# A change to a kernel

A Trainium2 kernel in raw Bass. Each change is traced through the code before it is run; then its result is given, and at the end why.

## The inputs

The reference program's inputs, by name, type and shape:

~~~text
L0_attn_hidden_states: float32 [8, 512, 128]
L0_attn_norm_w: float32 [128]
L0_attn_in_proj_w: float32 [128, 5152]
L0_attn_conv_w: float32 [3072, 4]
L0_attn_conv_b: float32 [3072]
L0_attn_dt_bias: float32 [32]
L0_attn_A_log: float32 [32]
L0_attn_D: float32 [32]
L0_attn_gate_norm_w: float32 [2048]
L0_attn_out_proj_w: float32 [2048, 128]
L0_ffn_ln1_g: float32 [128]
L0_ffn_ln1_b: float32 [128]
L0_ffn_w1: float32 [512, 128]
L0_ffn_b1: float32 [512]
L0_ffn_ln2_g: float32 [512]
L0_ffn_ln2_b: float32 [512]
L0_ffn_w2: float32 [128, 512]
L0_ffn_b2: float32 [128]
~~~

## The kernel

This version passes the check below. Parts that the changes do not touch are left out, as marked.

~~~python
from contextlib import ExitStack
import concourse.bass as bass
from concourse import mybir
F32 = mybir.dt.float32
F32R = mybir.dt.float32r
BF16 = mybir.dt.bfloat16
ALU = mybir.AluOpType
ACT = mybir.ActivationFunctionType
AX_X = mybir.AxisListType.X
P = 128
NB, S, DM = 8, 512, 128
H, HP, G, NS, KW = 32, 64, 8, 64, 4
DI = H * HP
CH = S // P
NCH = NB * CH
UNITS, R = G // 2, 4
SLOTS = UNITS * R
TILES = 10
CONVS = 6
HID = 512
HT = HID // P
EPS = 1e-5
Z0, X0, B0, C0, DT0 = 0, DI, 2 * DI, 2 * DI + G * NS, 2 * DI + 2 * G * NS
DPROJ = DT0 + H
PLAN = [[2, 3], [0, 1], [4], [5]]
CONV_ORDER = [(q, t) for q in range(UNITS) for r in range(R) for t in PLAN[r]]
NCONV = len(CONV_ORDER)
def tap_numbers():
    found, n = {}, 0
    for q in range(UNITS):
        for r in range(R):
            for shift in range(1, KW):
                for t in PLAN[r]:
                    found[q, t, shift] = n
                    n += 1
    return found
TAP = tap_numbers()
NTAP = len(TAP)
LAG_SSD, LAG_M, LAG_STATE, LAG_Y, LAG_SUM, LAG_VAR, LAG_FACTOR, LAG_NORM, LAG_OUT = 4, 5, 6, 7, 8, 12, 13, 14, 15
XN_SLOT = 8
XO_SLOT = LAG_OUT
def back(b, n, lag):
    m = n - lag
    while m < 0:
        b, m = b - 1, m + SLOTS
    if isinstance(b, int) and not 0 <= b < NB:
        return None
    return b, m
def following(b):
    return None if isinstance(b, int) and b + 1 >= NB else b + 1
# ... lines 51 to 68 left out
MISC = misc_plan()
PROJ = [(4 * q + r, t) for q in range(UNITS) for r in range(R) for t in PLAN[r] + ["z"]]
assert len(PROJ) % 2 == 0
def proj_position(n, t):
    return PROJ.index((n, t))
assert len(MISC) % 2 == 0
def build(nc, hid_in, norm_w, in_w, conv_w, conv_b, dt_bias, a_log, d_skip, gnorm_w, out_w,
          ln1_g, ln1_b, w1, b1, ln2_g, ln2_b, w2, b2, out):
    ctx = ExitStack()
    with ctx:
        def sb(name, shape, dt=F32):
            return ctx.enter_context(nc.sbuf_tensor(name, shape, dt))
        def pb(name, shape, dt=F32):
            return ctx.enter_context(nc.psum_tensor(name, shape, dt))
        def sem(name):
            return ctx.enter_context(nc.semaphore(name))
        ident4 = sb("ident4", [P, S])
        ident = ident4[:, 0:P]
# ... lines 87 to 89 left out
        neghalf = sb("neghalf", [P, 8])
        inv_dm = sb("inv_dm", [P, 8])
        eps_c = sb("eps_c", [P, 8])
# ... lines 93 to 106 left out
        fg1 = sb("fg1", [P, 1])
        fb1 = sb("fb1", [P, 1])
        fg2 = sb("fg2", [P, HT])
        fb2 = sb("fb2", [P, HT])
# ... lines 111 to 113 left out
        xn_dram = nc.dram_tensor("xn_scratch", (P, NCH, DM), F32, kind="Internal").ap()
        res_dram = nc.dram_tensor("residual_scratch", (P, NCH, DM), F32, kind="Internal").ap()
        x1_dram = nc.dram_tensor("x1_scratch", (P, NCH, DM), F32, kind="Internal").ap()
        xn_hi = sb("xn_hi", [P, 2, S], F32R)
        xn_lo = sb("xn_lo", [P, 2, S], F32R)
        xn_stage = sb("xn_stage", [P, CH, DM])
        r_stage = sb("r_stage", [P, CH, DM])
        conv = sb("conv", [P, 4, S])
        bt = sb("bt", [P, CH, P])
        chan = sb("chan", [P, 2 * CONVS - 1, S])
        gate = sb("gate", [P, R, S])
        cbs = sb("cbs", [P, 2, S])
        lm = sb("lm", [P, 4, 2, S])
        xdt = sb("xdt", [P, 4, S])
        cdec = sb("cdec", [P, 4, S])
# ... lines 129 to 132 left out
        gated = sb("gated", [P, 2, R, S])
        sq = sb("sq", [P, S])
        ssum = sb("ssum", [P, 2, S])
# ... lines 136 to 140 left out
        def xn_of(ring, b):
            return ring[:, bass.ds(b % 2, 1), :].rearrange("p a s -> p (a s)")
        def chan_of(q, t):
            return 0 if t == 0 else 1 + (CONVS - 1) * (q % 2) + t - 1
        bank = [pb(f"bank{i}", [P, S]) for i in range(8)]
# ... lines 146 to 148 left out
        work = chan[:, :, :].rearrange("p a s -> p (a s)")
        flat = [t.rearrange("p a s -> p (a s)") for t in (gate[:, :, :], cdec[:, :, :], conv[:, :, :])]
        gflat = gated[:, :, :, :].rearrange("p a b s -> p (a b s)")
# ... lines 152 to 160 left out
        ones = cdec[:, 0, 0:P]
# ... lines 162 to 199 left out
        x1_loaded = sem("x1_loaded")
# ... lines 201 to 204 left out
        silu_done = sem("silu_done")
# ... lines 206 to 234 left out
        xo_ready = sem("xo_ready")
# ... lines 236 to 239 left out
        f_msum = sem("f_msum")
        f_cent = sem("f_cent")
        f_sq = sem("f_sq")
        f_sqsum = sem("f_sqsum")
        f_rr = sem("f_rr")
        f_xn = sem("f_xn")
        f_t = sem("f_t")
        f_tcopy = sem("f_tcopy")
        f_mm1 = sem("f_mm1")
        f_h = sem("f_h")
        f_gelu = sem("f_gelu")
        f_stats = sem("f_stats")
        f_aggr = sem("f_aggr")
        f_r2 = sem("f_r2")
        f_nrm = sem("f_nrm")
        f_nt = sem("f_nt")
        f_ntcopy = sem("f_ntcopy")
        f_mm2 = sem("f_mm2")
        f_o1 = sem("f_o1")
        f_o2 = sem("f_o2")
        f_stored = sem("f_stored")
        q_load = sem("q_load")
        q_ones = sem("q_ones")
        q_abs = sem("q_abs")
        q_tot = sem("q_tot")
        q_step = sem("q_step")
        q_t = sem("q_t")
        q_copied = sem("q_copied")
        def after(eng, s, per, b, i):
            if isinstance(b, int) and b * per + i + 1 <= 0:
                return
            eng.wait_ge(s, b * per + (i + 1))
        def raw_t(i):
            return work[:, 1024 * i:1024 * i + 1024].rearrange("p (c d) -> p c d", d=DM)
        fst = conv[:, 0, :]
        fmv = conv[:, 1, 0:2 * CH].rearrange("p (c k) -> p c k", k=2)
        fr2 = conv[:, 1, 64:64 + CH]
        fbn = conv[:, 1, 128:128 + 6 * CH].rearrange("p (c k) -> p c k", k=6)
        w1t = gate[:, 0, :]
        w2t = gate[:, 1, :]
        fd = gate[:, 2, :].rearrange("p (c d) -> p c d", d=DM)
        fsq = gate[:, 3, :].rearrange("p (c d) -> p c d", d=DM)
        fxn = xdt[:, 0, :].rearrange("p (c d) -> p c d", d=DM)
        fxt = xdt[:, 1, :]
        bias1 = xdt[:, 2, :]
        bias2 = xdt[:, 3, 0:DM]
        fh = lm[:, 0:2, :, :].rearrange("p a b s -> p (a b) s")
        fge = lm[:, 2:4, :, :].rearrange("p a b s -> p (a b) s")
        x1_all = gflat.rearrange("p (c d) -> p c d", d=DM)
        fnt = work[:, 3072:5120].rearrange("p (t s) -> p t s", s=S)
        fo = cdec[:, 1, :].rearrange("p (c d) -> p c d", d=DM)
        qs = ssum[:, 0, :]
        wq = work[:, 1024:2048]
        wq2 = work[:, 2048:3072]
        def tile_sources(q):
            found = []
            bsrc = raw_w2[:, P * q:P * q + P]
            csrc = raw_w2[:, G * NS + P * q:G * NS + P * q + P]
            found.append((0, (bsrc, lambda w: w[:, q, 0, :])))
            found.append((1, (csrc, lambda w: w[:, q, 1, :])))
            for t0, at in ((2, X0), (CONVS, Z0)):
                src = raw_w[:, at + 512 * q:at + 512 * q + 512].rearrange("p (a r d) -> p r a d", a=2, r=R)
                found.append((t0, (src, lambda w, t0=t0: w[:, q, t0:t0 + R, :].rearrange("p r (a d) -> p r a d", a=2))))
            return found
        NSMALL = 3 + 2 * UNITS * 4 + 4 + 4
        def misc_position(kind, n, k=0):
            return [j for j, x in enumerate(MISC) if x[0] == n and x[1] == kind][k]
        def misc_of(kind, n, k=0):
            return misc_bank[misc_position(kind, n, k) % 2][:, :]
        block = ctx.enter_context(nc.Block())
        @block.sync
        def _(sp):
# ... lines 312 to 349 left out
            def batch(b):
                if following(b) is not None:
                    sp.wait_ge(xnt_ready, b + 1)
                    sp.dma_start(xn_stage[:, :, :], xn_dram[:, bass.ds((b + 1) * CH, CH), :]).then_inc(staged, 16)
                if not (isinstance(b, int) and b == 0):
                    sp.wait_ge(x1_done, b)
                    sp.dma_start(x1_dram[:, bass.ds((b - 1) * CH, CH), :], r_stage[:, :, :]).then_inc(x1_stored, 16)
                    sp.wait_ge(x1_stored, b * 16)
                if not (isinstance(b, int) and b == NB):
                    sp.dma_start(r_stage[:, :, :], res_dram[:, bass.ds(b * CH, CH), :]).then_inc(res_loaded, 16)
            batch(0)
            with sp.Fori(1, NB - 1) as b:
                batch(b)
            batch(NB - 1)
            batch(NB)
            sp.dma_start(x1_all, x1_dram).then_inc(x1_loaded, 16)
            sp.dma_start(work[:, 0:HID].rearrange("p (t d) -> p t d", d=DM), w1.rearrange("(t p) d -> p t d", p=P)).then_inc(q_load, 16)
            sp.dma_start(work[:, HID:2 * HID], w2).then_inc(q_load, 16)
            sp.dma_start(bias1[:, :], b1.rearrange("(o h) -> o h", o=1).broadcast_to([P, HID])).then_inc(q_load, 16)
            sp.dma_start(bias2[:, :], b2.rearrange("(o h) -> o h", o=1).broadcast_to([P, DM])).then_inc(q_load, 16)
            out_v = out.rearrange("b (c p) d -> b p c d", p=P)
            with sp.Fori(0, NB) as b:
                sp.wait_ge(f_o2, b + 1)
                sp.dma_start(out_v[bass.ds(b, 1)].rearrange("b p c d -> p (b c) d"),
                             x1_all[:, bass.ds(b * CH, CH), :]).then_inc(f_stored, 16)
            sp.wait_ge(f_stored, 16 * NB)
        @block.gpsimd
        def _(gp):
            gp.memset(ident4[:, :], 0.0).then_inc(consts, 1)
            gp.memset(ident_b[:, :], 0.0).then_inc(consts, 1)
            gp.memset(sel[:, :, :], 0.0).then_inc(consts, 1)
            gp.memset(neghalf[:, :], -0.5).then_inc(consts, 1)
            gp.memset(inv_dm[:, :], 1.0 / DM).then_inc(consts, 1)
            gp.memset(eps_c[:, :], EPS).then_inc(consts, 1)
            gp.memset(one_c[:, :], 1.0).then_inc(consts, 1)
            gp.memset(zeros, 0.0).then_inc(consts, 1)
# ... lines 386 to 404 left out
            def rsqrt_chain(s, n0, vsum, r1, r2, rr, width):
                inv, eps, exponent = inv_dm[:, 0:width], eps_c[:, 0:width], neghalf[:, 0:width]
                gp.tensor_tensor(r2, vsum, inv, ALU.mult).then_inc(s, 1)
                gp.wait_ge(s, n0 + 1)
                gp.tensor_tensor(r1, r2, eps, ALU.add).then_inc(s, 1)
                gp.wait_ge(s, n0 + 2)
                gp.tensor_tensor(r1, r1, exponent, ALU.pow).then_inc(s, 1)
                gp.wait_ge(s, n0 + 3)
                gp.tensor_tensor(rr, r1, r1, ALU.mult).then_inc(s, 1)
                gp.wait_ge(s, n0 + 4)
                gp.tensor_tensor(r2, rr, r2, ALU.mult).then_inc(s, 1)
                gp.wait_ge(s, n0 + 5)
                gp.tensor_tensor(r2, r2, eps, ALU.add).then_inc(s, 1)
                gp.wait_ge(s, n0 + 6)
                gp.tensor_tensor(r2, r2, exponent, ALU.pow).then_inc(s, 1)
                gp.wait_ge(s, n0 + 7)
                gp.tensor_tensor(rr, r1, r2, ALU.mult).then_inc(s, 1)
# ... lines 422 to 431 left out
            def slot(b, n):
                q, r = divmod(n, R)
                if back(b, n, LAG_NORM) is not None:
                    bb, m = back(b, n, LAG_NORM)
                    v = m // R
                    after(gp, rbc_copied, UNITS, bb, v)
                    after(gp, sq_done, SLOTS, bb, m)
                    gp.tensor_tensor(gated[:, v % 2, m % R, :], gated[:, v % 2, m % R, :], rbs[:, :], ALU.mult).then_inc(normed, 1)
                ssd = back(b, n, LAG_M)
                if ssd is not None:
                    bb, m = ssd
                    mq, mr = divmod(m, R)
                    after(gp, xdt_done, SLOTS, bb, m)
                    after(gp, scanned, 2 * SLOTS, bb, 2 * m + 1)
                    after(gp, s_ready, SLOTS, bb, m - 2)
                    for a in range(2):
                        ldec = (lm[:, mr, a, :].rearrange("p (c i) -> p c i", c=CH)[:, 0:CH - 1, P - 1:P]
                                .broadcast_to([P, CH - 1, HP]))
                        gp.tensor_tensor(xw[:, mr % 2, :, HP * a:HP * a + HP],
                                         xdt[:, mr, :].rearrange("p (c d) -> p c d", c=CH)[:, 0:CH - 1, HP * a:HP * a + HP],
                                         ldec, ALU.mult).then_inc(xw_done, 1)
                    after(gp, cb_copied, 2 * UNITS, bb, 2 * mq + 1)
                    after(gp, xw_done, 2 * SLOTS, bb, 2 * m + 1)
                    gp.tensor_tensor(lm[:, mr, :, :], lm[:, mr, :, :], cbs[:, :, :], ALU.mult).then_inc(m_done, 1)
                yy = back(b, n, LAG_SUM)
                if yy is not None and yy[1] % R > 0:
                    bb, m = yy
                    after(gp, sq_done, SLOTS, bb, m)
                    after(gp, ssum_step, 3 * UNITS, bb, 3 * (m // R) + m % R - 2)
                    gp.tensor_tensor(ssum[:, m // R % 2, :], ssum[:, m // R % 2, :], sq[:, :], ALU.add).then_inc(ssum_step, 1)
                if r == 0 and back(b, n, LAG_VAR) is not None:
                    bb, m = back(b, n, LAG_VAR)
                    v = m // R
                    after(gp, var_copied, UNITS, bb, v)
                    after(gp, rexp_done, UNITS, bb, v - 1)
                    gp.tensor_tensor(rtok[:, :], vtok[:, :], neghalf[:, 0:2 * CH], ALU.pow).then_inc(rstd_done, 1)
            for n in range(SLOTS):
                slot(0, n)
# ... lines 470 to 475 left out
            with gp.Fori(0, NB) as b:
                gp.wait_ge(f_sqsum, b + 1)
                rsqrt_chain(f_rr, b * 8, fst[:, 4:8], fst[:, 12:16], fst[:, 16:20], fst[:, 20:24], 4)
                gp.wait_ge(f_aggr, b * 2 + 2)
                gp.tensor_tensor(fr2[:, :], fmv[:, :, 1], neghalf[:, 0:CH], ALU.pow).then_inc(f_r2, 1)
        @block.scalar
        def _(act):
            for i in range(4):
                act.wait_ge(cent, i + 1)
                act.activation(raw_t(i), xc[i], ACT.Square).then_inc(sqd, 1)
            act.wait_ge(w_norm, 1)
            act.activation(wdt_hi[:, :], raw_w2[:, DT0 - 4096:DT0 - 4096 + H], ACT.Copy).then_inc(w_split_dt, 1)
            act.wait_ge(w_norm, 2)
            for q in range(UNITS):
                for t0, src in tile_sources(q):
                    act.activation(src[1](w_hi), src[0], ACT.Copy).then_inc(whi, 1)
            for b in range(NB):
                act.wait_ge(xn_t, b + 1)
# ... lines 494 to 513 left out
            def slot(b, n):
# ... lines 515 to 596 left out
                if r == 1 and back(b, n, LAG_FACTOR) is not None:
# ... lines 598 to 600 left out
                    after(act, normed, SLOTS, bb, 4 * v - 1)
                    act.activation(rbs[:, :], misc_of("rbc", n), ACT.Copy).then_inc(rbc_copied, 1)
            for n in range(SLOTS):
                slot(0, n)
# ... lines 605 to 610 left out
            act.wait_ge(q_load, 64)
            for k in range(2):
                act.activation(wq[:, HID * k:HID * k + HID], work[:, HID * k:HID * k + HID], ACT.Abs,
                               accum_out=qs[:, k:k + 1]).then_inc(q_abs, 1)
            for k in range(2):
                act.wait_ge(q_t, k + 1)
                act.activation((w1t, w2t)[k], bank[1 + k][:, :], ACT.Copy).then_inc(q_copied, 1)
            with act.Fori(0, NB) as b:
                act.wait_ge(f_cent, b + 1)
                act.activation(fsq, fd, ACT.Square).then_inc(f_sq, 1)
                act.wait_ge(f_t, b + 1)
                act.activation(fxt, bank[0][:, :], ACT.Identity, scale=fg1[:, :], bias=fb1[:, :]).then_inc(f_tcopy, 1)
                for c in range(CH):
                    act.wait_ge(f_h, b * CH + (c + 1))
                    act.activation(fge[:, c, :], fh[:, c, :], ACT.Gelu).then_inc(f_gelu, 1)
                for t in range(HT):
                    act.wait_ge(f_nt, b * HT + (t + 1))
                    act.activation(fnt[:, t, :], bank[3 + t % 2][:, :], ACT.Identity, scale=fg2[:, t:t + 1],
                                   bias=fb2[:, t:t + 1]).then_inc(f_ntcopy, 1)
        @block.vector
        def _(dve):
            V = nc.vector
            dve.wait_ge(x_loaded, 64)
            for i in range(4):
                V.tensor_reduce(stat[:, 8 * i:8 * i + 8], xg[i], AX_X, ALU.add).then_inc(mean_sum, 1)
            dve.wait_ge(mean_sum, 4)
            V.tensor_scalar(stat[:, 32:64], stat[:, 0:32], 1.0 / DM, None, ALU.mult).then_inc(mean_sum, 1)
            dve.wait_ge(mean_sum, 5)
            for i in range(4):
# ... lines 640 to 671 left out
            def chain(ins):
                nonlocal step
                step += 1
                ins.then_inc(dtstep_v, 1)
                dve.wait_ge(dtstep_v, step)
# ... lines 677 to 740 left out
            def slot(b, n):
# ... lines 742 to 810 left out
                if n == XO_SLOT and back(b, n, SLOTS) is not None:
# ... lines 812 to 814 left out
                    xs = r_stage[:, :, :]
                    V.tensor_tensor(xs, misc_of("xo", n).rearrange("p (c d) -> p c d", d=DM), xs, ALU.add).then_inc(x1_done, 1)
            for n in range(SLOTS):
                slot(0, n)
# ... lines 819 to 821 left out
            for b in (NB - 1, NB):
                for n in range(SLOTS):
                    slot(b, n)
            dve.wait_ge(x1_loaded, 16)
            qn = 0
            def qchain(ins):
                nonlocal qn
                qn += 1
                ins.then_inc(q_step, 1)
                dve.wait_ge(q_step, qn)
            V.memset(ones, 1.0).then_inc(q_ones, 1)
            dve.wait_ge(q_tot, 1)
            mean, scale, inv = qs[:, 4:6], qs[:, 8:10], qs[:, 12:14]
            qchain(V.tensor_scalar(mean, bank[0][:, 0:2], 1.0 / (HID * DM), EPS, ALU.mult, ALU.max))
            qchain(V.reciprocal(scale, mean))
            qchain(V.reciprocal(inv, scale))
            MAGIC = 1.5 * 2.0 ** 23
            for k in range(2):
                w, t = work[:, HID * k:HID * k + HID], wq[:, HID * k:HID * k + HID]
                qchain(V.tensor_scalar(t, w, scale[:, k:k + 1], 2.0, ALU.mult, ALU.min))
                qchain(V.tensor_scalar(t, t, -2.0, MAGIC, ALU.max, ALU.add))
                qchain(V.tensor_scalar(t, t, MAGIC, None, ALU.subtract))
                qchain(V.tensor_scalar(t, t, 1.0, -1.0, ALU.min, ALU.max))
                qchain(V.scalar_tensor_tensor(out=t, in0=t, scalar=inv[:, k:k + 1], in1=w, op0=ALU.mult, op1=ALU.subtract))
                qchain(V.tensor_tensor(wq2[:, HID * k:HID * k + HID], w, t, ALU.add))
            with dve.Fori(0, NB) as b:
                xs = x1_all[:, bass.ds(b * CH, CH), :]
                V.tensor_reduce(fst[:, 0:4], xs, AX_X, ALU.add).then_inc(f_msum, 1)
                dve.wait_ge(f_msum, 2 * b + 1)
                V.tensor_scalar(fst[:, 24:28], fst[:, 0:4], 1.0 / DM, None, ALU.mult).then_inc(f_msum, 1)
                dve.wait_ge(f_msum, 2 * b + 2)
                V.tensor_tensor(fd, xs, fst[:, 24:28].unsqueeze(2).broadcast_to([P, CH, DM]), ALU.subtract).then_inc(f_cent, 1)
                dve.wait_ge(f_sq, b + 1)
                V.tensor_reduce(fst[:, 4:8], fsq, AX_X, ALU.add).then_inc(f_sqsum, 1)
                dve.wait_ge(f_rr, b * 8 + 8)
                V.tensor_tensor(fxn, fd, fst[:, 20:24].unsqueeze(2).broadcast_to([P, CH, DM]), ALU.mult).then_inc(f_xn, 1)
                for c in range(CH):
                    dve.wait_ge(f_mm1, b * CH + (c + 1))
                    V.tensor_tensor(fh[:, c, :], bank[1 + c % 2][:, :], bias1[:, :], ALU.add).then_inc(f_h, 1)
                for c in range(CH):
                    dve.wait_ge(f_gelu, b * CH + (c + 1))
                    if c > 0:
                        dve.wait_ge(f_stats, b * (2 * CH) + max(1, 2 * c - 2))
                    V.bn_stats(fbn[:, c, :], fge[:, c, :]).then_inc(f_stats, 1)
                    if c > 0:
                        V.bn_aggr(fmv[:, c - 1, :], fbn[:, c - 1, :]).then_inc(f_stats, 1)
                dve.wait_ge(f_stats, b * (2 * CH) + 2 * CH - 1)
                V.tensor_scalar(fmv[:, 0:CH - 1, 1:2], fmv[:, 0:CH - 1, 1:2], EPS, None, ALU.add).then_inc(f_aggr, 1)
                V.bn_aggr(fmv[:, CH - 1, :], fbn[:, CH - 1, :]).then_inc(f_stats, 1)
                dve.wait_ge(f_stats, b * (2 * CH) + 2 * CH)
                V.tensor_scalar(fmv[:, CH - 1:CH, 1:2], fmv[:, CH - 1:CH, 1:2], EPS, None, ALU.add).then_inc(f_aggr, 1)
                dve.wait_ge(f_r2, b + 1)
                for c in range(CH):
                    V.tensor_scalar(fge[:, c, :], fge[:, c, :], fmv[:, c, 0:1], fr2[:, c:c + 1],
                                    ALU.subtract, ALU.mult).then_inc(f_nrm, 1)
                dve.wait_ge(f_mm2, b + 1)
                V.tensor_tensor(fo, bank[5][:, :].rearrange("p (c d) -> p c d", d=DM),
                                bias2[:, :].unsqueeze(1).broadcast_to([P, CH, DM]), ALU.add).then_inc(f_o1, 1)
                dve.wait_ge(f_o1, b + 1)
                V.tensor_tensor(xs, fo, xs, ALU.add).then_inc(f_o2, 1)
        @block.tensor
        def _(pe):
            MM, TR = nc.tensor.matmul, nc.tensor.transpose
            pe.wait_ge(consts, 26)
            pe.wait_ge(w_split_dt, 2)
            def dt_products(b):
                pe.wait_ge(xnlo, b + 1)
                for c in range(CH):
                    dst = bank[2 + b // 4][:, H * (CH * (b % 4) + c):H * (CH * (b % 4) + c + 1)]
                    tok = slice(P * c, P * c + P)
                    MM(dst, xn_hi[:, b % 2, tok], wdt_hi[:, :], start=True, stop=False)
                    MM(dst, xn_lo[:, b % 2, tok], wdt_hi[:, :], start=False, stop=False)
                    last = MM(dst, xn_hi[:, b % 2, tok], wdt_lo[:, :], start=False, stop=True)
                last.then_inc(dt_mm, 1)
# ... lines 896 to 973 left out
            def transpose_xn(src, dst):
                for c in range(CH):
                    last = TR(dst[:, P * c:P * c + P], src[:, c, :], ident)
                last.then_inc(xnt_ready, 1)
# ... lines 978 to 992 left out
            def spread(bb, m, k):
                i = 3 * m + k
                pm, pk = divmod(i - 2, 3)
                if pk < 2:
                    after(pe, scanned, 2 * SLOTS, bb, 2 * pm + pk)
                else:
                    after(pe, cdec_done, SLOTS, bb, pm)
                first = (0, P, HP)[k]
                MM(bc_bank[i % 2][:, :], sel[:, m, first:first + P], (pr_parts if k == 2 else da_parts)[:, bass.ds(bb * S, S)],
                   start=True, stop=True).then_inc(bc_ready, 1)
# ... lines 1003 to 1114 left out
            pe.wait_ge(q_abs, 2)
            pe.wait_ge(q_ones, 1)
            MM(bank[0][:, 0:2], ones, qs[:, 0:2], start=True, stop=True).then_inc(q_tot, 1)
            for k in range(2):
                pe.wait_ge(q_step, 9 + 6 * k)
                for t in range(HT):
                    last = TR(bank[1 + k][:, P * t:P * t + P], wq2[:, HID * k + P * t:HID * k + P * t + P], ident)
                last.then_inc(q_t, 1)
            pe.wait_ge(q_copied, 2)
            with pe.Fori(0, NB) as b:
                pe.wait_ge(f_xn, b + 1)
                for c in range(CH):
                    last = TR(bank[0][:, P * c:P * c + P], fxn[:, c, :], ident)
                last.then_inc(f_t, 1)
                pe.wait_ge(f_tcopy, b + 1)
                for c in range(CH):
                    if c >= 2:
                        pe.wait_ge(f_h, b * CH + (c - 1))
                    MM(bank[1 + c % 2][:, :], fxt[:, P * c:P * c + P], w1t, start=True, stop=True).then_inc(f_mm1, 1)
                pe.wait_ge(f_nrm, b * CH + CH)
                for t in range(HT):
                    if t >= 2:
                        pe.wait_ge(f_ntcopy, b * HT + (t - 1))
                    for c in range(CH):
                        last = TR(bank[3 + t % 2][:, P * c:P * c + P], fge[:, c, P * t:P * t + P], ident)
                    last.then_inc(f_nt, 1)
                pe.wait_ge(f_ntcopy, b * HT + HT)
                for c in range(CH):
                    for t in range(HT):
                        last = MM(bank[5][:, P * c:P * c + P], fnt[:, t, P * c:P * c + P], w2t[:, P * t:P * t + P],
                                  start=(t == 0), stop=(t == HT - 1))
                last.then_inc(f_mm2, 1)
_INS = ["L0_attn_hidden_states", "L0_attn_norm_w", "L0_attn_in_proj_w", "L0_attn_conv_w", "L0_attn_conv_b",
# ... lines 1148 to 1150 left out
def kernel(**inputs):
# ... lines 1152 to 1156 left out
    for name in _INS:
        a = _np.ascontiguousarray(inputs[name])
        arrays[f"in_{name}"] = a
        args.append(nc.dram_tensor(f"in_{name}", a.shape, mybir.dt.from_np(a.dtype), kind="ExternalInput").ap())
    out = nc.dram_tensor("out_tokens", (NB, S, DM), F32, kind="ExternalOutput").ap()
# ... lines 1162 to 1165 left out
~~~

## The check

Each version is built for the chip and then run in the instruction-level simulator with its race detector on. The run must end, and the outputs must be finite and agree with the reference within bounds. A version can fail by a data race, a semaphore race, a deadlock, NaN or inf, wrong values, a read of memory that it has not written, or a refusal by the build. The simulator fills memory that was never written with NaN and refuses most reads of bytes that still belong to an earlier tile.

## Change 1, to the kernel above

~~~diff
--- before.py
+++ after.py
@@ -20,6 +20,7 @@
 HID = 512
 HT = HID // P
 EPS = 1e-5
+MAGIC = 1.5 * 2.0 ** 23
 Z0, X0, B0, C0, DT0 = 0, DI, 2 * DI, 2 * DI + G * NS, 2 * DI + 2 * G * NS
 DPROJ = DT0 + H
 PLAN = [[2, 3], [0, 1], [4], [5]]
@@ -37,6 +38,7 @@
 TAP = tap_numbers()
 NTAP = len(TAP)
 LAG_SSD, LAG_M, LAG_STATE, LAG_Y, LAG_SUM, LAG_VAR, LAG_FACTOR, LAG_NORM, LAG_OUT = 4, 5, 6, 7, 8, 12, 13, 14, 15
+QUANT_SLOT = 7
 XN_SLOT = 8
 XO_SLOT = LAG_OUT
 def back(b, n, lag):
@@ -104,6 +106,8 @@
         dtb = sb("dtb", [P, H])
         alog = sb("alog", [P, H])
         aexp = sb("aexp", [P, 2, H])
+        w1t = sb("w1t", [P, HID])
+        w2t = sb("w2t", [P, HID])
         fg1 = sb("fg1", [P, 1])
         fb1 = sb("fb1", [P, 1])
         fg2 = sb("fg2", [P, HT])
@@ -197,7 +201,6 @@
         xn_stored = sem("xn_stored")
         res_loaded = sem("res_loaded")
         x1_stored = sem("x1_stored")
-        x1_loaded = sem("x1_loaded")
         hi_done = sem("hi_done")
         lo_done = sem("lo_done")
         acc_init = sem("acc_init")
@@ -237,27 +240,29 @@
         pr_scan = sem("pr_scan")
         dt_aux = sem("dt_aux")
         out_step = sem("out_step")
-        f_msum = sem("f_msum")
-        f_cent = sem("f_cent")
-        f_sq = sem("f_sq")
-        f_sqsum = sem("f_sqsum")
-        f_rr = sem("f_rr")
+        f_loaded = sem("f_loaded")
+        f_xstats = sem("f_xstats")
+        f_xaggr = sem("f_xaggr")
+        f_xeps = sem("f_xeps")
+        f_xr = sem("f_xr")
         f_xn = sem("f_xn")
+        f_xb = sem("f_xb")
         f_t = sem("f_t")
         f_tcopy = sem("f_tcopy")
         f_mm1 = sem("f_mm1")
         f_h = sem("f_h")
         f_gelu = sem("f_gelu")
-        f_stats = sem("f_stats")
-        f_aggr = sem("f_aggr")
-        f_r2 = sem("f_r2")
+        f_hstats = sem("f_hstats")
+        f_haggr = sem("f_haggr")
+        f_heps = sem("f_heps")
+        f_hr = sem("f_hr")
         f_nrm = sem("f_nrm")
         f_nt = sem("f_nt")
         f_ntcopy = sem("f_ntcopy")
         f_mm2 = sem("f_mm2")
-        f_o1 = sem("f_o1")
-        f_o2 = sem("f_o2")
+        f_out = sem("f_out")
         f_stored = sem("f_stored")
+        b_load = sem("b_load")
         q_load = sem("q_load")
         q_ones = sem("q_ones")
         q_abs = sem("q_abs")
@@ -271,26 +276,38 @@
             eng.wait_ge(s, b * per + (i + 1))
         def raw_t(i):
             return work[:, 1024 * i:1024 * i + 1024].rearrange("p (c d) -> p c d", d=DM)
-        fst = conv[:, 0, :]
-        fmv = conv[:, 1, 0:2 * CH].rearrange("p (c k) -> p c k", k=2)
-        fr2 = conv[:, 1, 64:64 + CH]
-        fbn = conv[:, 1, 128:128 + 6 * CH].rearrange("p (c k) -> p c k", k=6)
-        w1t = gate[:, 0, :]
-        w2t = gate[:, 1, :]
-        fd = gate[:, 2, :].rearrange("p (c d) -> p c d", d=DM)
-        fsq = gate[:, 3, :].rearrange("p (c d) -> p c d", d=DM)
+        qw, qt = conv[:, 0:2, :], conv[:, 2:4, :]
+        ones = xn_stage[:, 0, :]
+        qs = xn_stage[:, 1, :]
+        fx = gated[:, 0, 0:2, :].rearrange("p a (c d) -> p a c d", d=DM)
+        fxb = gated[:, 0, 2:4, :].rearrange("p a (c d) -> p a c d", d=DM)
+        fo = gated[:, 1, 0:2, :].rearrange("p a (c d) -> p a c d", d=DM)
         fxn = xdt[:, 0, :].rearrange("p (c d) -> p c d", d=DM)
         fxt = xdt[:, 1, :]
         bias1 = xdt[:, 2, :]
         bias2 = xdt[:, 3, 0:DM]
-        fh = lm[:, 0:2, :, :].rearrange("p a b s -> p (a b) s")
-        fge = lm[:, 2:4, :, :].rearrange("p a b s -> p (a b) s")
-        x1_all = gflat.rearrange("p (c d) -> p c d", d=DM)
-        fnt = work[:, 3072:5120].rearrange("p (t s) -> p t s", s=S)
-        fo = cdec[:, 1, :].rearrange("p (c d) -> p c d", d=DM)
-        qs = ssum[:, 0, :]
-        wq = work[:, 1024:2048]
-        wq2 = work[:, 2048:3072]
+        fh = gate[:, :, :]
+        fge = lm[:, :, :, :].rearrange("p (k a) b s -> p k (a b) s", k=2)
+        fnt = cdec[:, :, :]
+        fst = sq[:, :]
+        bn_x = fst[:, 0:6 * CH].rearrange("p (c k) -> p c k", k=6)
+        mv_x = fst[:, 32:32 + 2 * CH].rearrange("p (c k) -> p c k", k=2)
+        ve_x, r_x = fst[:, 48:48 + CH], fst[:, 64:64 + CH]
+        bn_h = fst[:, 128:128 + 6 * CH].rearrange("p (c k) -> p c k", k=6)
+        mv_h = fst[:, 160:160 + 2 * CH].rearrange("p (c k) -> p c k", k=2)
+        ve_h, r_h = fst[:, 176:176 + CH], fst[:, 192:192 + CH]
+        h_bank = (bank[1], bank[2], bank[6], bank[7])
+        def ffn_steps(eng, step):
+            step(0, 0)
+            step(1, 1)
+            with eng.Fori(1, NB // 2) as k:
+                step(k * 2, 0)
+                step(k * 2 + 1, 1)
+            step(NB, 0)
+        def reach(eng, s, value, per, more=0):
+            if isinstance(value, int) and value * per + more <= 0:
+                return
+            eng.wait_ge(s, value * per + more)
         def tile_sources(q):
             found = []
             bsrc = raw_w2[:, P * q:P * q + P]
@@ -361,17 +378,27 @@
             with sp.Fori(1, NB - 1) as b:
                 batch(b)
             batch(NB - 1)
+            sp.wait_ge(silu_done, NB * NCONV)
+            sp.dma_start(qw[:, 0, :].rearrange("p (t d) -> p t d", d=DM), w1.rearrange("(t p) d -> p t d", p=P)).then_inc(q_load, 16)
+            sp.dma_start(qw[:, 1, :], w2).then_inc(q_load, 16)
             batch(NB)
-            sp.dma_start(x1_all, x1_dram).then_inc(x1_loaded, 16)
-            sp.dma_start(work[:, 0:HID].rearrange("p (t d) -> p t d", d=DM), w1.rearrange("(t p) d -> p t d", p=P)).then_inc(q_load, 16)
-            sp.dma_start(work[:, HID:2 * HID], w2).then_inc(q_load, 16)
-            sp.dma_start(bias1[:, :], b1.rearrange("(o h) -> o h", o=1).broadcast_to([P, HID])).then_inc(q_load, 16)
-            sp.dma_start(bias2[:, :], b2.rearrange("(o h) -> o h", o=1).broadcast_to([P, DM])).then_inc(q_load, 16)
+            sp.dma_start(bias1[:, :], b1.rearrange("(o h) -> o h", o=1).broadcast_to([P, HID])).then_inc(b_load, 16)
+            sp.dma_start(bias2[:, :], b2.rearrange("(o h) -> o h", o=1).broadcast_to([P, DM])).then_inc(b_load, 16)
             out_v = out.rearrange("b (c p) d -> b p c d", p=P)
-            with sp.Fori(0, NB) as b:
-                sp.wait_ge(f_o2, b + 1)
-                sp.dma_start(out_v[bass.ds(b, 1)].rearrange("b p c d -> p (b c) d"),
-                             x1_all[:, bass.ds(b * CH, CH), :]).then_inc(f_stored, 16)
+            def store(j, par):
+                sp.wait_ge(f_out, j + 1)
+                sp.dma_start(out_v[bass.ds(j, 1)].rearrange("b p c d -> p (b c) d"), fo[:, par, :, :]).then_inc(f_stored, 16)
+            def step(i, par):
+                late = not (isinstance(i, int) and i < 2)
+                if late:
+                    sp.wait_ge(f_xn, (i - 1) * CH)
+                    sp.wait_ge(f_xb, i - 1)
+                if not (isinstance(i, int) and i == NB):
+                    sp.dma_start(fx[:, par, :, :], x1_dram[:, bass.ds(i * CH, CH), :]).then_inc(f_loaded, 16)
+                if late:
+                    store(i - 2, par)
+            ffn_steps(sp, step)
+            store(NB - 1, 1)
             sp.wait_ge(f_stored, 16 * NB)
         @block.gpsimd
         def _(gp):
@@ -473,11 +500,29 @@
             for b in (NB - 1, NB):
                 for n in range(SLOTS):
                     slot(b, n)
-            with gp.Fori(0, NB) as b:
-                gp.wait_ge(f_sqsum, b + 1)
-                rsqrt_chain(f_rr, b * 8, fst[:, 4:8], fst[:, 12:16], fst[:, 16:20], fst[:, 20:24], 4)
-                gp.wait_ge(f_aggr, b * 2 + 2)
-                gp.tensor_tensor(fr2[:, :], fmv[:, :, 1], neghalf[:, 0:CH], ALU.pow).then_inc(f_r2, 1)
+            gp.wait_ge(xo_ready, NB)
+            gp.wait_ge(b_load, 32)
+            def step(i, par):
+                front = not (isinstance(i, int) and i >= NB)
+                j = i - 1
+                if front:
+                    reach(gp, f_xaggr, i, CH, CH)
+                    gp.tensor_tensor(ve_x, mv_x[:, :, 1], eps_c[:, 0:CH], ALU.add).then_inc(f_xeps, 1)
+                    reach(gp, f_xeps, i, 1, 1)
+                    reach(gp, f_xn, i, CH)
+                    gp.tensor_tensor(r_x, ve_x, neghalf[:, 0:CH], ALU.pow).then_inc(f_xr, 1)
+                if not (isinstance(i, int) and i == 0):
+                    reach(gp, f_haggr, j, CH, CH)
+                    gp.tensor_tensor(ve_h, mv_h[:, :, 1], eps_c[:, 0:CH], ALU.add).then_inc(f_heps, 1)
+                    reach(gp, f_heps, j, 1, 1)
+                    reach(gp, f_nrm, j, CH)
+                    gp.tensor_tensor(r_h, ve_h, neghalf[:, 0:CH], ALU.pow).then_inc(f_hr, 1)
+                if front:
+                    reach(gp, f_loaded, i, 16, 16)
+                    reach(gp, f_out, i, 1, -1)
+                    gp.tensor_tensor(fxb[:, par, :, :], fx[:, par, :, :],
+                                     bias2[:, :].unsqueeze(1).broadcast_to([P, CH, DM]), ALU.add).then_inc(f_xb, 1)
+            ffn_steps(gp, step)
         @block.scalar
         def _(act):
             for i in range(4):
@@ -608,25 +653,34 @@
             for b in (NB - 1, NB):
                 for n in range(SLOTS):
                     slot(b, n)
-            act.wait_ge(q_load, 64)
-            for k in range(2):
-                act.activation(wq[:, HID * k:HID * k + HID], work[:, HID * k:HID * k + HID], ACT.Abs,
-                               accum_out=qs[:, k:k + 1]).then_inc(q_abs, 1)
+                    if (b, n) == (NB, QUANT_SLOT):
+                        act.wait_ge(q_load, 32)
+                        for k in range(2):
+                            act.activation(qt[:, k, :], qw[:, k, :], ACT.Abs, accum_out=qs[:, k:k + 1]).then_inc(q_abs, 1)
             for k in range(2):
                 act.wait_ge(q_t, k + 1)
-                act.activation((w1t, w2t)[k], bank[1 + k][:, :], ACT.Copy).then_inc(q_copied, 1)
-            with act.Fori(0, NB) as b:
-                act.wait_ge(f_cent, b + 1)
-                act.activation(fsq, fd, ACT.Square).then_inc(f_sq, 1)
-                act.wait_ge(f_t, b + 1)
-                act.activation(fxt, bank[0][:, :], ACT.Identity, scale=fg1[:, :], bias=fb1[:, :]).then_inc(f_tcopy, 1)
-                for c in range(CH):
-                    act.wait_ge(f_h, b * CH + (c + 1))
-                    act.activation(fge[:, c, :], fh[:, c, :], ACT.Gelu).then_inc(f_gelu, 1)
-                for t in range(HT):
-                    act.wait_ge(f_nt, b * HT + (t + 1))
-                    act.activation(fnt[:, t, :], bank[3 + t % 2][:, :], ACT.Identity, scale=fg2[:, t:t + 1],
-                                   bias=fb2[:, t:t + 1]).then_inc(f_ntcopy, 1)
+                act.activation((w1t, w2t)[k][:, :], bank[k][:, :], ACT.Copy).then_inc(q_copied, 1)
+            def step(i, par):
+                front = not (isinstance(i, int) and i >= NB)
+                rear = not (isinstance(i, int) and i == 0)
+                j = i - 1
+                if front:
+                    reach(act, f_t, i, 1, 1)
+                    reach(act, f_mm1, i, CH)
+                    act.activation(fxt, bank[0][:, :], ACT.Identity, scale=fg1[:, :], bias=fb1[:, :]).then_inc(f_tcopy, 1)
+                for half in range(2):
+                    if rear:
+                        for t in (2 * half, 2 * half + 1):
+                            reach(act, f_nt, j, HT, t + 1)
+                            reach(act, f_mm2, j, 1)
+                            act.activation(fnt[:, t, :], bank[3 + t % 2][:, :], ACT.Identity, scale=fg2[:, t:t + 1],
+                                           bias=fb2[:, t:t + 1]).then_inc(f_ntcopy, 1)
+                    if front:
+                        for c in (2 * half, 2 * half + 1):
+                            reach(act, f_h, i, CH, c + 1)
+                            act.activation(fge[:, par, c, :], fh[:, c, :], ACT.Gelu).then_inc(f_gelu, 1)
+            act.wait_ge(xo_ready, NB)
+            ffn_steps(act, step)
         @block.vector
         def _(dve):
             V = nc.vector
@@ -819,66 +873,89 @@
             with dve.Fori(1, NB - 1) as b:
                 for n in range(SLOTS):
                     slot(b, n)
+            def quantise():
+                qn = 0
+                def qchain(ins):
+                    nonlocal qn
+                    qn += 1
+                    ins.then_inc(q_step, 1)
+                    dve.wait_ge(q_step, qn)
+                V.memset(ones, 1.0).then_inc(q_ones, 1)
+                dve.wait_ge(q_tot, 1)
+                mean, scale, inv = qs[:, 4:6], qs[:, 8:10], qs[:, 12:14]
+                qchain(V.tensor_scalar(mean, bank[0][:, 0:2], 1.0 / (HID * DM), EPS, ALU.mult, ALU.max))
+                qchain(V.reciprocal(scale, mean))
+                qchain(V.reciprocal(inv, scale))
+                for k in range(2):
+                    w, t = qw[:, k, :], qt[:, k, :]
+                    qchain(V.tensor_scalar(t, w, scale[:, k:k + 1], 2.0, ALU.mult, ALU.min))
+                    qchain(V.tensor_scalar(t, t, -2.0, MAGIC, ALU.max, ALU.add))
+                    qchain(V.tensor_scalar(t, t, MAGIC, None, ALU.subtract))
+                    qchain(V.tensor_scalar(t, t, 1.0, -1.0, ALU.min, ALU.max))
+                    qchain(V.scalar_tensor_tensor(out=t, in0=t, scalar=inv[:, k:k + 1], in1=w, op0=ALU.mult, op1=ALU.subtract))
+                    qchain(V.tensor_tensor(w, w, t, ALU.add))
             for b in (NB - 1, NB):
                 for n in range(SLOTS):
                     slot(b, n)
-            dve.wait_ge(x1_loaded, 16)
-            qn = 0
-            def qchain(ins):
-                nonlocal qn
-                qn += 1
-                ins.then_inc(q_step, 1)
-                dve.wait_ge(q_step, qn)
-            V.memset(ones, 1.0).then_inc(q_ones, 1)
-            dve.wait_ge(q_tot, 1)
-            mean, scale, inv = qs[:, 4:6], qs[:, 8:10], qs[:, 12:14]
-            qchain(V.tensor_scalar(mean, bank[0][:, 0:2], 1.0 / (HID * DM), EPS, ALU.mult, ALU.max))
-            qchain(V.reciprocal(scale, mean))
-            qchain(V.reciprocal(inv, scale))
-            MAGIC = 1.5 * 2.0 ** 23
-            for k in range(2):
-                w, t = work[:, HID * k:HID * k + HID], wq[:, HID * k:HID * k + HID]
-                qchain(V.tensor_scalar(t, w, scale[:, k:k + 1], 2.0, ALU.mult, ALU.min))
-                qchain(V.tensor_scalar(t, t, -2.0, MAGIC, ALU.max, ALU.add))
-                qchain(V.tensor_scalar(t, t, MAGIC, None, ALU.subtract))
-                qchain(V.tensor_scalar(t, t, 1.0, -1.0, ALU.min, ALU.max))
-                qchain(V.scalar_tensor_tensor(out=t, in0=t, scalar=inv[:, k:k + 1], in1=w, op0=ALU.mult, op1=ALU.subtract))
-                qchain(V.tensor_tensor(wq2[:, HID * k:HID * k + HID], w, t, ALU.add))
-            with dve.Fori(0, NB) as b:
-                xs = x1_all[:, bass.ds(b * CH, CH), :]
-                V.tensor_reduce(fst[:, 0:4], xs, AX_X, ALU.add).then_inc(f_msum, 1)
-                dve.wait_ge(f_msum, 2 * b + 1)
-                V.tensor_scalar(fst[:, 24:28], fst[:, 0:4], 1.0 / DM, None, ALU.mult).then_inc(f_msum, 1)
-                dve.wait_ge(f_msum, 2 * b + 2)
-                V.tensor_tensor(fd, xs, fst[:, 24:28].unsqueeze(2).broadcast_to([P, CH, DM]), ALU.subtract).then_inc(f_cent, 1)
-                dve.wait_ge(f_sq, b + 1)
-                V.tensor_reduce(fst[:, 4:8], fsq, AX_X, ALU.add).then_inc(f_sqsum, 1)
-                dve.wait_ge(f_rr, b * 8 + 8)
-                V.tensor_tensor(fxn, fd, fst[:, 20:24].unsqueeze(2).broadcast_to([P, CH, DM]), ALU.mult).then_inc(f_xn, 1)
-                for c in range(CH):
-                    dve.wait_ge(f_mm1, b * CH + (c + 1))
-                    V.tensor_tensor(fh[:, c, :], bank[1 + c % 2][:, :], bias1[:, :], ALU.add).then_inc(f_h, 1)
-                for c in range(CH):
-                    dve.wait_ge(f_gelu, b * CH + (c + 1))
-                    if c > 0:
-                        dve.wait_ge(f_stats, b * (2 * CH) + max(1, 2 * c - 2))
-                    V.bn_stats(fbn[:, c, :], fge[:, c, :]).then_inc(f_stats, 1)
-                    if c > 0:
-                        V.bn_aggr(fmv[:, c - 1, :], fbn[:, c - 1, :]).then_inc(f_stats, 1)
-                dve.wait_ge(f_stats, b * (2 * CH) + 2 * CH - 1)
-                V.tensor_scalar(fmv[:, 0:CH - 1, 1:2], fmv[:, 0:CH - 1, 1:2], EPS, None, ALU.add).then_inc(f_aggr, 1)
-                V.bn_aggr(fmv[:, CH - 1, :], fbn[:, CH - 1, :]).then_inc(f_stats, 1)
-                dve.wait_ge(f_stats, b * (2 * CH) + 2 * CH)
-                V.tensor_scalar(fmv[:, CH - 1:CH, 1:2], fmv[:, CH - 1:CH, 1:2], EPS, None, ALU.add).then_inc(f_aggr, 1)
-                dve.wait_ge(f_r2, b + 1)
-                for c in range(CH):
-                    V.tensor_scalar(fge[:, c, :], fge[:, c, :], fmv[:, c, 0:1], fr2[:, c:c + 1],
-                                    ALU.subtract, ALU.mult).then_inc(f_nrm, 1)
-                dve.wait_ge(f_mm2, b + 1)
-                V.tensor_tensor(fo, bank[5][:, :].rearrange("p (c d) -> p c d", d=DM),
-                                bias2[:, :].unsqueeze(1).broadcast_to([P, CH, DM]), ALU.add).then_inc(f_o1, 1)
-                dve.wait_ge(f_o1, b + 1)
-                V.tensor_tensor(xs, fo, xs, ALU.add).then_inc(f_o2, 1)
+                    if (b, n) == (NB, QUANT_SLOT):
+                        quantise()
+            dve.wait_ge(xo_ready, NB)
+            def step(i, par):
+                front = not (isinstance(i, int) and i >= NB)
+                rear = not (isinstance(i, int) and i == 0)
+                j = i - 1
+                if front:
+                    for c in range(CH):
+                        if c == 0:
+                            reach(dve, f_loaded, i, 16, 16)
+                            reach(dve, f_xn, i, CH)
+                        else:
+                            reach(dve, f_xstats, i, CH, c)
+                        V.bn_stats(bn_x[:, c, :], fx[:, par, c, :]).then_inc(f_xstats, 1)
+                        if c > 0:
+                            V.bn_aggr(mv_x[:, c - 1, :], bn_x[:, c - 1, :]).then_inc(f_xaggr, 1)
+                    reach(dve, f_xstats, i, CH, CH)
+                    if not rear:
+                        V.bn_aggr(mv_x[:, CH - 1, :], bn_x[:, CH - 1, :]).then_inc(f_xaggr, 1)
+                if rear:
+                    for c in range(CH):
+                        reach(dve, f_gelu, j, CH, c + 1)
+                        reach(dve, f_hstats, j, CH, c)
+                        if c == 0:
+                            reach(dve, f_nrm, j, CH)
+                        V.bn_stats(bn_h[:, c, :], fge[:, 1 - par, c, :]).then_inc(f_hstats, 1)
+                        if c > 0:
+                            V.bn_aggr(mv_h[:, c - 1, :], bn_h[:, c - 1, :]).then_inc(f_haggr, 1)
+                        elif front:
+                            V.bn_aggr(mv_x[:, CH - 1, :], bn_x[:, CH - 1, :]).then_inc(f_xaggr, 1)
+                    reach(dve, f_hstats, j, CH, CH)
+                    if not front:
+                        V.bn_aggr(mv_h[:, CH - 1, :], bn_h[:, CH - 1, :]).then_inc(f_haggr, 1)
+                if front:
+                    reach(dve, f_xr, i, 1, 1)
+                    reach(dve, f_t, i, 1)
+                    for c in range(CH):
+                        V.tensor_scalar(fxn[:, c, :], fx[:, par, c, :], mv_x[:, c, 0:1], r_x[:, c:c + 1],
+                                        ALU.subtract, ALU.mult).then_inc(f_xn, 1)
+                        if c == 0 and rear:
+                            V.bn_aggr(mv_h[:, CH - 1, :], bn_h[:, CH - 1, :]).then_inc(f_haggr, 1)
+                if rear:
+                    reach(dve, f_hr, j, 1, 1)
+                    for c in range(CH):
+                        V.tensor_scalar(fge[:, 1 - par, c, :], fge[:, 1 - par, c, :], mv_h[:, c, 0:1], r_h[:, c:c + 1],
+                                        ALU.subtract, ALU.mult).then_inc(f_nrm, 1)
+                if front:
+                    for c in range(CH):
+                        reach(dve, f_mm1, i, CH, c + 1)
+                        V.tensor_tensor(fh[:, c, :], h_bank[c][:, :], bias1[:, :], ALU.add).then_inc(f_h, 1)
+                if rear:
+                    reach(dve, f_mm2, j, 1, 1)
+                    reach(dve, f_xb, j, 1, 1)
+                    reach(dve, f_stored, j, 16, -16)
+                    V.tensor_tensor(fo[:, 1 - par, :, :], bank[5][:, :].rearrange("p (c d) -> p c d", d=DM),
+                                    fxb[:, 1 - par, :, :], ALU.add).then_inc(f_out, 1)
+            dve.wait_ge(b_load, 32)
+            ffn_steps(dve, step)
         @block.tensor
         def _(pe):
             MM, TR = nc.tensor.matmul, nc.tensor.transpose
@@ -1112,38 +1189,50 @@
             for b in (NB - 1, NB):
                 for n in range(SLOTS):
                     slot(b, n)
-            pe.wait_ge(q_abs, 2)
-            pe.wait_ge(q_ones, 1)
-            MM(bank[0][:, 0:2], ones, qs[:, 0:2], start=True, stop=True).then_inc(q_tot, 1)
+                    if (b, n) == (NB, QUANT_SLOT):
+                        pe.wait_ge(q_abs, 2)
+                        pe.wait_ge(q_ones, 1)
+                        MM(bank[0][:, 0:2], ones, qs[:, 0:2], start=True, stop=True).then_inc(q_tot, 1)
             for k in range(2):
                 pe.wait_ge(q_step, 9 + 6 * k)
                 for t in range(HT):
-                    last = TR(bank[1 + k][:, P * t:P * t + P], wq2[:, HID * k + P * t:HID * k + P * t + P], ident)
+                    last = TR(bank[k][:, P * t:P * t + P], qw[:, k, P * t:P * t + P], ident)
                 last.then_inc(q_t, 1)
             pe.wait_ge(q_copied, 2)
-            with pe.Fori(0, NB) as b:
-                pe.wait_ge(f_xn, b + 1)
-                for c in range(CH):
-                    last = TR(bank[0][:, P * c:P * c + P], fxn[:, c, :], ident)
-                last.then_inc(f_t, 1)
-                pe.wait_ge(f_tcopy, b + 1)
-                for c in range(CH):
-                    if c >= 2:
-                        pe.wait_ge(f_h, b * CH + (c - 1))
-                    MM(bank[1 + c % 2][:, :], fxt[:, P * c:P * c + P], w1t, start=True, stop=True).then_inc(f_mm1, 1)
-                pe.wait_ge(f_nrm, b * CH + CH)
-                for t in range(HT):
-                    if t >= 2:
-                        pe.wait_ge(f_ntcopy, b * HT + (t - 1))
-                    for c in range(CH):
-                        last = TR(bank[3 + t % 2][:, P * c:P * c + P], fge[:, c, P * t:P * t + P], ident)
-                    last.then_inc(f_nt, 1)
-                pe.wait_ge(f_ntcopy, b * HT + HT)
-                for c in range(CH):
-                    for t in range(HT):
-                        last = MM(bank[5][:, P * c:P * c + P], fnt[:, t, P * c:P * c + P], w2t[:, P * t:P * t + P],
-                                  start=(t == 0), stop=(t == HT - 1))
-                last.then_inc(f_mm2, 1)
+            def step(i, par):
+                front = not (isinstance(i, int) and i >= NB)
+                rear = not (isinstance(i, int) and i == 0)
+                j = i - 1
+                def hidden_transposes(tiles):
+                    for t in tiles:
+                        reach(pe, f_nrm, j, CH, CH)
+                        reach(pe, f_ntcopy, j, HT, t - 1)
+                        for c in range(CH):
+                            last = TR(bank[3 + t % 2][:, P * c:P * c + P], fge[:, 1 - par, c, P * t:P * t + P], ident)
+                        last.then_inc(f_nt, 1)
+                if front:
+                    reach(pe, f_xn, i, CH, CH)
+                    reach(pe, f_tcopy, i, 1)
+                    for c in range(CH):
+                        last = TR(bank[0][:, P * c:P * c + P], fxn[:, c, :], ident)
+                    last.then_inc(f_t, 1)
+                if rear:
+                    hidden_transposes((0, 1))
+                if front:
+                    reach(pe, f_tcopy, i, 1, 1)
+                    for c in range(CH):
+                        reach(pe, f_h, i, CH, c + 1 - CH)
+                        MM(h_bank[c][:, :], fxt[:, P * c:P * c + P], w1t[:, :], start=True, stop=True).then_inc(f_mm1, 1)
+                if rear:
+                    hidden_transposes((2, 3))
+                    reach(pe, f_ntcopy, j, HT, HT)
+                    reach(pe, f_out, j, 1)
+                    for c in range(CH):
+                        for t in range(HT):
+                            last = MM(bank[5][:, P * c:P * c + P], fnt[:, t, P * c:P * c + P], w2t[:, P * t:P * t + P],
+                                      start=(t == 0), stop=(t == HT - 1))
+                    last.then_inc(f_mm2, 1)
+            ffn_steps(pe, step)
 _INS = ["L0_attn_hidden_states", "L0_attn_norm_w", "L0_attn_in_proj_w", "L0_attn_conv_w", "L0_attn_conv_b",
         "L0_attn_dt_bias", "L0_attn_A_log", "L0_attn_D", "L0_attn_gate_norm_w", "L0_attn_out_proj_w",
         "L0_ffn_ln1_g", "L0_ffn_ln1_b", "L0_ffn_w1", "L0_ffn_b1", "L0_ffn_ln2_g", "L0_ffn_ln2_b", "L0_ffn_w2",
~~~

### Trace

1. Hunks in order.
 - Module: adds `MAGIC` and `QUANT_SLOT = 7`.
 - SBUF: adds `w1t` and `w2t`, 2 KiB per partition each.
 - Semaphores: drops `x1_loaded` and part of the old FFN set; adds `f_loaded`, `f_xstats`, `f_xaggr`, `f_xr`, `f_xb`, `f_out`, `b_load` and others.
 - Aliases: `qw`/`qt` in `conv`; `ones`/`qs` in `xn_stage`; `fx`, `fxb`, `fo` in `gated`; `fh` in `gate`; `fge` in `lm`; `fnt` in `cdec`; `fst` in `sq`; `h_bank` = banks 1, 2, 6, 7. Adds `ffn_steps` and `reach`.
 - Sync: weights load after the last silu; `fx` is loaded and `fo` stored per step.
 - Gpsimd: variance plus eps, pow, and `fxb = fx + bias2`.
 - Scalar: Abs at slot (8, 7); copies from banks 0 and 1; pipelined steps.
 - Vector: `quantise()` at (8, 7); pipelined statistics and normalisation.
 - Tensor: total at (8, 7); transposes to banks 0 and 1; pipelined steps.

2. Names. `ones = cdec[:, 0, 0:P]` stays, and the later line rebinds the closure name to `xn_stage[:, 0, :]`. Any use of that name in the omitted startup moves too; those lines are left out. In vector, `chain` has `nonlocal step`, an integer, and `def step` rebinds it. The rebinding follows every printed `slot` call, and `quantise` uses only `qchain`, so it does no harm there. `MAGIC` is visible at module level.

3. Space. Growth is 4 KiB per partition. Several allocations are left out, so no total can be formed.

4. Quantisation. Can `qw` overwrite a live `conv`? `sp.wait_ge(silu_done, NB * NCONV)` asks for 8 * 24 = 192 before the DMA. Scalar waits `q_load, 32`, the full sum of two DMAs, so mixed increments do not matter. PE waits `q_abs, 2` and `q_ones, 1`, and vector waits `q_tot, 1`. Three chained steps plus six per matrix give 9 and 15, matching `9 + 6 * k`. Bank 0's total is read at `q_step` 1, before the transpose that waits for 9. Whether banks 0 and 1 are free at (8, 7) depends on the omitted bank assignments; no finding rests on that.

5. Steps and parity. `ffn_steps` calls 0 and 1, then k = 1..3 gives 2..7, then 8. Parity is i % 2 throughout. Step 8 has only a rear for j = 7, using `1 - par` = 1.

6. Is there a deadlock? At step 1 vector issues x statistics, then waits `f_gelu` 1; scalar's gelu of batch 0 needs `f_h` 1, issued in vector's step 0. The last x aggregate follows in the c = 0 branch, so `f_xaggr` reaches 8 and gpsimd yields `f_xr` 2. Vector normalises x and issues the last h aggregate, giving `f_haggr` 4 and `f_hr` 1. PE gets `f_xn` 8 and `f_nrm` 4, both issued before vector waits for `f_mm1`. Scalar's first-half `fnt` copies and gelus need `f_nt` and `f_h` in an order PE and vector supply. Middle step i = 4 and last step i = 8 repeat this without a cycle; at 8 the `if not front` branch issues the missing h aggregate.

7. PSUM reuse. For j = 3, t = 0, PE waits `f_ntcopy` 12 - 1 = 11, the copy of batch 2's t = 2 from the same bank 3. For `h_bank[c]`, i = 4, c = 0, the wait is `f_h` 13, the read of batch 3's c = 0. Bank 5 waits `f_out` j. `fxt` waits `f_mm1` i*4, and `fnt` waits `f_mm2` j. These close.

8. SBUF statistics. `mv_x` is rewritten after `f_xn` i*4, `mv_h` after `f_nrm` j*4; `r_x` and `r_h` carry the same waits on gpsimd. `fxb[par]` waits `f_out` i - 1, so the reader of batch i - 2 is done. Vector's reads of `bn_x` and `bn_h` after its own writes are covered by `f_xstats` and `f_hstats`.

9. The `fx` loads. The first issue is `sp.dma_start(fx[:, par, :, :], ...).then_inc(f_loaded, 16)` at step 0, then the same at step 1, because `late` is false for both and no store or wait lies between. Both transfers can be in flight on `f_loaded`. Vector's first wait is `reach(dve, f_loaded, i, 16, 16)` with i = 0: value 16. Which increments meet it? The Trainium skill's DMA page says each DMA's 16 is made of separate per-engine completions, that completion is not FIFO per issuing engine, and that two DMAs in flight sharing one semaphore can satisfy the earlier wait with the later one's increments. So 16 may be, say, 12 from load 0 and 4 from load 1, and `V.bn_stats(bn_x[:, 0, :], fx[:, 0, 0, :])` may read unlanded bytes. Could another wait cover it? `xo_ready` and `b_load, 32` precede and speak of other work. Gpsimd's `f_loaded` 16 has the same weakness.

10. Does it close later? At i = 2 sync waits `f_xn` 4 and `f_xb` 1, which prove load 0 consumed but say nothing of load 1. Load 2 goes out while load 1 may be outstanding, and vector's wait for 32 is again ambiguous. The pattern holds up to i = 7, where the wait is for 128 and all increments are needed.

11. The stores. Vector waits `reach(dve, f_stored, j, 16, -16)`: for j = 2 the value is 16, meant as store 0. Sync issues store 0 after `f_out` 1 and store 1 after `f_out` 2, with no `f_stored` wait between. Vector reaches this wait after `f_out` 2, so both stores may be in flight and store 1 can help reach 16 while store 0 still reads `fo[:, 0]`. This is a second instance. In the earlier version `f_stored` was awaited only at its total, 128, and `x1_loaded` covered one DMA, so neither ambiguity existed. The printed loops on `staged`, `res_loaded` and `x1_stored` keep one DMA outstanding each.

12. Remaining DMA. `bias1` and `bias2` use `b_load`, awaited only as 32. The x1 loads follow `x1_stored` 128, the full total, so DRAM contents are ready.

13. Weighing. The fault met first is `f_loaded`: two unordered DMAs increment it and an intermediate value of 16 is awaited, on every schedule since nothing separates the issues. `f_stored` follows at j = 2. The data hazard on `fx` comes from that ambiguous wait, so the forecast is a semaphore race; residual doubt lies in how the detector treats DMAs of one queue and in the omitted bank and startup lines.

Verdict before the run: it fails with a semaphore race (chance of passing: 23 in 100).

### Result

The version failed with a semaphore race.

~~~text
SemaphoreRace: DVE (I-5253) waits for semaphore $177 f_loaded >= 16, which can be met by SP (I-179) (incremented it to 16) and also by SP (I-180) (incremented it to 32): on hardware the wait may pass after either.
~~~

## Trying a fix

Step 9 found this: DVE's `f_loaded >= 16` for batch 0 can be met by SP I-179 or I-180, the first two `fx` loads. Step 11's `f_stored` has the same slip. Each buffer parity can have its own load and store semaphore, because same-parity transfers are separated by consumption and neighbouring ones are not.

~~~diff
--- before.py
+++ after.py
@@ -241,5 +241,5 @@
         dt_aux = sem("dt_aux")
         out_step = sem("out_step")
-        f_loaded = sem("f_loaded")
+        f_loaded = (sem("f_loaded0"), sem("f_loaded1"))
         f_xstats = sem("f_xstats")
         f_xaggr = sem("f_xaggr")
@@ -262,5 +262,5 @@
         f_mm2 = sem("f_mm2")
         f_out = sem("f_out")
-        f_stored = sem("f_stored")
+        f_stored = (sem("f_stored0"), sem("f_stored1"))
         b_load = sem("b_load")
         q_load = sem("q_load")
@@ -388,5 +388,5 @@
             def store(j, par):
                 sp.wait_ge(f_out, j + 1)
-                sp.dma_start(out_v[bass.ds(j, 1)].rearrange("b p c d -> p (b c) d"), fo[:, par, :, :]).then_inc(f_stored, 16)
+                sp.dma_start(out_v[bass.ds(j, 1)].rearrange("b p c d -> p (b c) d"), fo[:, par, :, :]).then_inc(f_stored[par], 16)
             def step(i, par):
                 late = not (isinstance(i, int) and i < 2)
@@ -395,10 +395,11 @@
                     sp.wait_ge(f_xb, i - 1)
                 if not (isinstance(i, int) and i == NB):
-                    sp.dma_start(fx[:, par, :, :], x1_dram[:, bass.ds(i * CH, CH), :]).then_inc(f_loaded, 16)
+                    sp.dma_start(fx[:, par, :, :], x1_dram[:, bass.ds(i * CH, CH), :]).then_inc(f_loaded[par], 16)
                 if late:
                     store(i - 2, par)
             ffn_steps(sp, step)
             store(NB - 1, 1)
-            sp.wait_ge(f_stored, 16 * NB)
+            for par in range(2):
+                sp.wait_ge(f_stored[par], 8 * NB)
         @block.gpsimd
         def _(gp):
@@ -519,5 +520,5 @@
                     gp.tensor_tensor(r_h, ve_h, neghalf[:, 0:CH], ALU.pow).then_inc(f_hr, 1)
                 if front:
-                    reach(gp, f_loaded, i, 16, 16)
+                    reach(gp, f_loaded[par], i, 8, 16 - 8 * par)
                     reach(gp, f_out, i, 1, -1)
                     gp.tensor_tensor(fxb[:, par, :, :], fx[:, par, :, :],
@@ -908,5 +909,5 @@
                     for c in range(CH):
                         if c == 0:
-                            reach(dve, f_loaded, i, 16, 16)
+                            reach(dve, f_loaded[par], i, 8, 16 - 8 * par)
                             reach(dve, f_xn, i, CH)
                         else:
@@ -952,5 +953,5 @@
                     reach(dve, f_mm2, j, 1, 1)
                     reach(dve, f_xb, j, 1, 1)
-                    reach(dve, f_stored, j, 16, -16)
+                    reach(dve, f_stored[1 - par], j, 8, -8 * (1 - par))
                     V.tensor_tensor(fo[:, 1 - par, :, :], bank[5][:, :].rearrange("p (c d) -> p c d", d=DM),
                                     fxb[:, 1 - par, :, :], ALU.add).then_inc(f_out, 1)
~~~

Loads 0 and 1 now count apart, each reaching 16; loads 2 and 3 ask for 32, issued only after `f_xn` and `f_xb` prove the earlier same-parity load consumed. Stores wait for 16 at j = 2 and 3, and for 64 per parity at the end. Two more semaphores are needed. The main doubt is a second fault hidden behind this one, perhaps in the left-out users of banks 0 and 1 or of `xn_stage`. Chance of passing: 79 in 100.

The patched version passed the check.

The run confirms the split in the simulator; the patched version was not run on a chip. The patch cures the fault: each semaphore has one transfer in flight when an intermediate count is awaited. It gives up no overlap and no part of the change, and costs two more semaphores. The `f_stored` half was not run alone, so no run proves that it was needed.

## Why change 1 failed

The deciding rule is in the Trainium skill's DMA page: a DMA's 16 is a sum of separate engine increments, completion is not FIFO per issuing engine, and an intermediate count on a semaphore shared by two DMAs in flight does not say which transfer landed. `V.bn_stats` could read stale `fx[:, 0]`, so wrong values are possible on a chip too. Before the change `x1_loaded` served one DMA, and `f_stored` was awaited only at its total, 128.

The trace in hindsight. Step 9 decided it, naming the two unseparated loads and the first wait for 16, and it holds. Step 11 named the same slip in `f_stored`, where vector waits for 16 at j = 2 with stores 0 and 1 possibly in flight; no run shows it alone, and the patched version removes it. The result settles step 13's doubt about the detector for these two loads: it does not take the increments of these two DMAs of one queue on one semaphore as landing in order. The bank doubt of step 4 and the `ones` doubt of step 2 rest on left-out lines; the patched version leaves both unchanged and passes in the simulator. Step 11's remark on `staged` and `res_loaded` also leans on left-out waits.

To carry over. When one bulk load or a wait on the total becomes double-buffered DMAs awaited one by one, check for each intermediate wait whether every DMA on that semaphore that the wait does not count is ordered after the wait, or after the completions that the wait counts. If one is ordered after neither, give each buffer its own semaphore, with reissue held until the buffer's previous transfer was awaited, or hold that DMA back.
